# A change to a kernel

A Trainium2 kernel in raw Bass. Each change is traced through the code before it is run; then its result is given, and at the end why.

## The inputs

The reference program's inputs, by name, type and shape:

~~~text
x: float32 [64, 128, 256]
ctx_768: float32 [64, 128, 192]
L0_xattn_w_q: float32 [256, 1024]
L0_xattn_w_k: float32 [192, 1024]
L0_xattn_w_v: float32 [192, 1024]
L0_xattn_w_o: float32 [1024, 256]
L0_xattn_b_o: float32 [256]
L0_ffn_gate: float32 [256, 8]
L0_ffn_W1: float32 [8, 256, 512]
L0_ffn_b1: float32 [8, 512]
L0_ffn_W2: float32 [8, 512, 256]
L0_ffn_b2: float32 [8, 256]
~~~

## The kernel

This version passes the check below. Parts that the changes do not touch are left out, as marked.

~~~python
from contextlib import ExitStack
import numpy as np
import concourse.bass as bass
from concourse import mybir
F32, F32R, I32, BF16 = mybir.dt.float32, mybir.dt.float32r, mybir.dt.int32, mybir.dt.bfloat16
ALU = mybir.AluOpType
ACT = mybir.ActivationFunctionType
AX = mybir.AxisListType
P = 128
HEAD = 64
EPS_LN = 1e-5
GUARD = 1e-12
TOP = 2
BIG = float(1 << 17)
EARLIER, PREV, CUR, NEXT = "earlier", "prev", "cur", "next"
class Signal:
    def __init__(self, sem, events, pairs):
        self.sem, self.events, self.pairs = sem, events, pairs
    def present(self, it):
        last = {EARLIER: self.pairs + 1, PREV: self.pairs, CUR: self.pairs - 1, NEXT: self.pairs - 2}
        first = {EARLIER: 2, PREV: 1, CUR: 0, NEXT: -1}
        return [name for name, of in self.events if first[of] <= it <= last[of]]
    def before(self, it):
        return sum(len(self.present(j)) for j in range(-1, it))
# ... lines 25 to 30 left out
def wait(engine, signal, it, name, back=0):
    value = signal.at(it, name)
    if isinstance(value, int):
        value -= back
        if value > 0:
            engine.wait_ge(signal.sem, value)
    else:
        engine.wait_ge(signal.sem, value - back)
def program(nc, x, ctx, w_q, w_k, w_v, w_o, b_o, gate, W1, b1, W2, b2, out):
    tokens, D = x.shape
    C = ctx.shape[1]
    INNER = w_q.shape[1]
    HEADS = INNER // HEAD
    E, _, H = W1.shape
    PAIRS = tokens // (2 * P)
    HALF = HEADS // 2
    CHUNKS = INNER // P
    SCALE = HEAD ** -0.5
    DC = D // P
# ... lines 50 to 68 stand in the diff
    assert len(A_EVENTS) % A_BANKS == 0
    HI_EVENTS = [e for e in A_EVENTS if e[0][0] in "tqk"]
    UNITS = [(f"u{n}", CUR) for n in range(8)]
    LATE = [("u6", PREV), ("u7", PREV)] + [(f"u{n}", CUR) for n in range(6)]
    NEAR = [("u7", PREV)] + [(f"u{n}", CUR) for n in range(7)]
    LAST = [("u5", PREV), ("u6", PREV), ("u7", PREV)] + [(f"u{n}", CUR) for n in range(5)]
    ex = ExitStack()
    with ex:
        def sem(name):
            return ex.enter_context(nc.semaphore(name))
        def signal(name, events):
            return Signal(sem(name), events, PAIRS)
        psum = [ex.enter_context(nc.psum_tensor(f"bank_{n}", [P, 512], F32))
                for n in ("a0", "a1", "a2", "s0", "s1", "t0", "t1", "v")]
        bank_a, bank_s, bank_t, bank_v = psum[0:3], psum[3:5], psum[5:7], psum[7]
        def sb_in(stack):
            return lambda name, shape, dt=F32: stack.enter_context(nc.sbuf_tensor(name, shape, dt))
        keep = sb_in(ex)
        ident = keep("ident", [P, P])
        before = keep("before", [P, E, E])
        run = keep("run", [P, E])
        region0 = keep("region0", [P, E])
        RAWS = 5
        UNIT = 1024
        STEPS = 4
# ... lines 94 to 105 left out
        with ExitStack() as a:
# ... lines 107 to 123 left out
            xres = sb("xres", [P, 2, D])
# ... lines 125 to 133 left out
            rows = sb("rows", [P, 2, ROW])
# ... lines 135 to 143 left out
            g_neg, g_log, g_exp = small("g_neg"), small("g_log", E), small("g_exp", E)
# ... lines 145 to 150 left out
            slot = sb("slot", [P, 2, 2], I32)
            def wide(t, n):
                return t.rearrange("p (m o) -> p m o", o=1).to_broadcast([P, t.shape[1], n])
            w_hi, w_lo = sem("w_hi"), sem("w_lo")
            zeroed = sem("zeroed")
            x_in, c_in, r_in, x1_out = sem("x_in"), sem("c_in"), sem("r_in"), sem("x1_out")
            sent = sem("sent")
            a_full, a_done = signal("a_full", A_EVENTS), signal("a_done", A_EVENTS)
            a_hi = signal("a_hi", HI_EVENTS)
            s_full, s_low, s_exp = signal("s_full", UNITS), signal("s_low", UNITS), signal("s_exp", UNITS)
# ... lines 161 to 176 stand in the diff
                WEIGHTS.append(([w[P:C, :], w[P:C, :]], d2[:, :], None))
            for c in range(0, CHUNKS, 4):
                WEIGHTS.append(([w_o[c * P:(c + 4) * P, :].rearrange("(c p) d -> p c d", p=P)],
# ... lines 180 to 186 stand in the diff
            stage_more = sb("stage_more", [P, NW - RAWS, 1024])
            def raw_of(n, like=None):
                raw = stage[:, n * UNIT:(n + 1) * UNIT] if n < RAWS else stage_more[:, n - RAWS, :]
# ... lines 190 to 199 left out
            def has(it, of):
                first, last = {EARLIER: (2, PAIRS + 1), PREV: (1, PAIRS), CUR: (0, PAIRS - 1), NEXT: (-1, PAIRS - 2)}[of]
                return not isinstance(it, int) or first <= it <= last
# ... lines 203 to 225 left out
                def body(it):
                    if has(it, NEXT) and not (isinstance(it, int) and it < 0):
                        wait(sp, ln1_step, it - 1, "ln1")
                        wait(sp, a_full, it - 1, "q00")
                        load_x(it)
                    if has(it, PREV):
                        wait(sp, a_done, it, "o1")
                        dst = out[bass.ds((it - 1) * (2 * P), 2 * P), :].rearrange("(b p) d -> p b d", p=P)
                        sp.dma_start(dst, x1[:, :, :]).then_inc(x1_out, 16)
                    if has(it, CUR):
                        src = x[bass.ds(it * (2 * P), 2 * P), :].rearrange("(b p) d -> p b d", p=P)
                        sp.dma_start(xres[:, :, :], src).then_inc(r_in, 16)
# ... lines 238 to 250 left out
            def _(pool):
# ... lines 252 to 263 left out
                pool.iota(expert_no[:, :], [[1, E]], base=0, channel_multiplier=0,
                          allow_small_or_imprecise_dtypes=True).then_inc(made, 1)
                pool.iota(pad[:, :, D], [[P, 2]], base=tokens, channel_multiplier=1,
                          allow_small_or_imprecise_dtypes=True).then_inc(made, 1)
                pool.iota(run[:, :], [[REGION, E]], base=0, channel_multiplier=0,
                          allow_small_or_imprecise_dtypes=True).then_inc(made, 1)
                pool.iota(region0[:, :], [[REGION, E]], base=0, channel_multiplier=0,
                          allow_small_or_imprecise_dtypes=True).then_inc(made, 1)
                pool.wait_ge(made, 15)
                pool.affine_select(out=ident[:, :], in_=ident[:, :], compare_op=ALU.not_equal, fill=1.0,
                                   base=0, pattern=[[-1, P]], channel_multiplier=1).then_inc(made, 1)
                pool.affine_select(out=upper[:, :], in_=upper[:, :], compare_op=ALU.is_ge, fill=1.0,
                                   base=0, pattern=[[-1, P]], channel_multiplier=1).then_inc(made, 1)
                pool.affine_select(out=before[:, :, :], in_=before[:, :, :], compare_op=ALU.is_ge, fill=1.0,
                                   base=0, pattern=[[-1, E], [1, E]], channel_multiplier=0).then_inc(made, 1)
                pool.wait_ge(made, 18)
                def rstd_of(it, k):
                    if k == 0:
                        wait(pool, ln1_step, it, "agg1")
                    else:
                        wait(pool, dve_step, it, "agg2")
                    pool.tensor_tensor(shifted[:, k, :], mean_var[:, k, :, 1], eps[:, :],
                                       ALU.add).then_inc(pool_step.sem, 1)
                    wait(pool, pool_step, it, f"shift{k + 1}")
                    pool.tensor_tensor(rstd[:, k, :], shifted[:, k, :], mhalf[:, :],
                                       ALU.pow).then_inc(pool_step.sem, 1)
                def norm(it, n):
                    wait(pool, s_inv, it + 1 if n == 7 else it, f"u{n}")
                    pool.tensor_tensor(prob[:, n % 4, :, :], prob[:, n % 4, :, :], wide(inv[:, n % 4, :], P),
# ... lines 293 to 321 stand in the diff
                                           bo[:, :].rearrange("p (o d) -> p o d", o=1).to_broadcast([P, 2, D]),
                                           ALU.add).then_inc(pool_step.sem, 1)
                def zero_keys():
                    wait(pool, pool_step, -1, "rstd1")
# ... lines 326 to 330 left out
                pool.dma_start(lists[E * REGION:E * REGION + TILE, :].rearrange("(b p) d -> p b d", p=P),
                               pad[:, :, :]).then_inc(sent, 16)
                iterations(pool, body)
                pool.wait_ge(sent, 64 * PAIRS + 16)
            @block.scalar
            def _(act):
# ... lines 337 to 369 left out
                def hi_out(it, name, n):
                    wait(act, v_full, it, name)
                    c = 4 * (n // 4) + 2 * (n % 2)
                    act.activation(ot[0][:, (n % 4) // 2, c:c + 2, :],
                                   bank_v[:, 0:2 * P].rearrange("p (c q) -> p c q", c=2), ACT.Copy).then_inc(v_hi.sem, 1)
                def body(it):
                    for n in range(8):
                        if isinstance(it, int) and (it, n) in WHEN:
                            prepare(*WHEN[it, n])
                        late, of = LATE[n]
                        if has(it, of):
                            copy_t(it, late, (n - 2) % 8)
                        if has(it, CUR):
                            exps(it, n)
                        for name, o in A_SLOTS[n]:
                            if (name, o) in HI_EVENTS and has(it, o):
# ... lines 386 to 392 stand in the diff
                            last.then_inc(g_exps.sem, 1)
                iterations(act, body)
            @block.vector
            def _(dve):
                def prepare(first, last):
                    for n in range(first, last):
# ... lines 399 to 404 left out
                        dve.tensor_tensor(lo, raw, hi.bitcast(F32), ALU.subtract).then_inc(w_lo, 1)
                done, routes = dve_step.sem, route_step.sem
                steps = (ln1_step.sem, dve_step.sem)
# ... lines 408 to 416 left out
                def second_part(it, name):
# ... lines 418 to 450 left out
                    elif k == 0:
                        base = run[:, :].rearrange("p (o e) -> p o e", o=1).to_broadcast([P, 2, E])
# ... lines 453 to 458 left out
                def low_out(it, name, n):
                    wait(dve, v_hi, it - 1 if n == 5 else it, name)
                    c = 4 * (n // 4) + 2 * (n % 2)
                    dve.tensor_tensor(ot[1][:, (n % 4) // 2, c:c + 2, :],
                                      bank_v[:, 0:2 * P].rearrange("p (c q) -> p c q", c=2),
                                      ot[0][:, (n % 4) // 2, c:c + 2, :].bitcast(F32),
                                      ALU.subtract).then_inc(v_lo.sem, 1)
# ... lines 466 to 472 left out
                def normalise(it, k, src, dst):
                    wait(dve, pool_step, it, f"rstd{k + 1}")
                    for b in range(2):
                        last = dve.tensor_scalar(dst[b], src[:, b, :], mean_var[:, k, b, 0:1], rstd[:, k, b:b + 1],
                                                 ALU.subtract, ALU.mult)
                    last.then_inc(steps[k], 1)
                def gate_scores(it):
# ... lines 480 to 486 stand in the diff
                    last.then_inc(routes, 1)
                    wait(dve, route_step, it, "g_best")
                    dve.scalar_tensor_tensor(g_sum[:, :], g_best[:, :, 0], GUARD, g_best[:, :, 1],
                                             ALU.max, ALU.add).then_inc(routes, 1)
                    for b in range(2):
                        last = dve.max_index(g_where[:, b, :], g_best[:, b, :], g_exp[:, b, :])
                    last.then_inc(routes, 1)
                    wait(dve, route_step, it, "g_sum")
                    dve.reciprocal(g_inv[:, :], g_sum[:, :]).then_inc(routes, 1)
                    wait(dve, route_step, it, "g_where")
                    for b in range(2):
                        each = expert_no[:, :].rearrange("p (o e) -> p o e", o=1).to_broadcast([P, TOP, E])
                        last = dve.tensor_tensor(g_one[:, b, :, :], each, wide(g_where[:, b, 0:TOP], E), ALU.is_equal)
                    last.then_inc(routes, 1)
                    wait(dve, route_step, it, "g_one")
                    dve.tensor_tensor(g_mask[:, :, :], g_one[:, :, 0, :], g_one[:, :, 1, :], ALU.add).then_inc(routes, 1)
                def gate_weights(it):
                    wait(dve, route_step, it, "g_mask")
                    dve.tensor_tensor(g_sel[:, :, :], g_mask[:, :, :], g_exp[:, :, :], ALU.mult).then_inc(routes, 1)
                    wait(dve, route_step, it, "g_sel")
                    dve.tensor_tensor(rows[:, :, D + 1:ROW], g_sel[:, :, :], wide(g_inv[:, :], E),
                                      ALU.mult).then_inc(routes, 1)
                def slots_of(it):
                    wait(dve, a_done, it, "f0")
                    for b in range(2):
                        place = p_pos[:, b, :].rearrange("p (o e) -> p o e", o=1).to_broadcast([P, TOP, E])
                        last = dve.tensor_tensor(p_one[:, b, :, :], g_one[:, b, :, :], place, ALU.mult)
                    last.then_inc(routes, 1)
                    wait(dve, route_step, it, "p_one")
                    dve.tensor_reduce(p_slot[:, :, :], p_one[:, :, :, :], AX.X, ALU.add).then_inc(routes, 1)
                    wait(dve, route_step, it, "p_slot")
                    dve.tensor_copy(slot[:, :, :], p_slot[:, :, :]).then_inc(routes, 1)
                def body(it):
# ... lines 520 to 568 stand in the diff
                def three(dst, stat, move, start, stop):
                    for m, (s, r) in enumerate(((0, 1), (1, 0), (0, 0))):
# ... lines 571 to 576 left out
                        last = pe.transpose(bank_t[n % 2][:, h * P:(h + 1) * P], prob[:, n % 4, h, :], ident[:, :])
                    last.then_inc(t_full.sem, 1)
# ... lines 579 to 585 stand in the diff
                        last = three(bank_s[n % 2][:, k * 2 * P:(k + 1) * 2 * P],
                                     [qt[s][:, g, c, b * P:(b + 1) * P] for s in range(2)],
                                     [kt[s][:, g, b, c, :, :].rearrange("p s k -> p (s k)") for s in range(2)], True, True)
                    last.then_inc(s_full.sem, 1)
# ... lines 590 to 598 stand in the diff
                    before_it = LAST[(n + 2) % 8][0]
                    wait(pe, v_lo, it, before_it)
# ... lines 601 to 607 left out
                def product(it, name):
                    dst = a_bank(it, name)
                    kind, k = name[0], int(name[-1])
                    wait(pe, a_done, it, name, A_BANKS)
# ... lines 612 to 650 left out
                    elif kind == "y":
                        wait(pe, dve_step, it, "ln2")
                        for c in range(DC):
                            last = pe.transpose(dst[:, c * P:(c + 1) * P], rows[:, k, c * P:(c + 1) * P], ident[:, :])
                    elif kind == "l":
                        wait(pe, a_done, it, "y1")
                        for b in range(2):
                            for c in range(DC):
                                last = pe.matmul(dst[:, b * E:(b + 1) * E], yt[:, b, c, :], gate_sb[:, c, :],
                                                 start=c == 0, stop=c == DC - 1)
# ... lines 661 to 670 left out
                def body(it):
                    for n in range(8):
# ... lines 673 to 681 stand in the diff
                            pe.wait_ge(const, 32)
                        late, of = LATE[n]
                        if has(it, of):
                            transposes(it, late, (n - 2) % 8)
                        if has(it, CUR):
# ... lines 687 to 692 stand in the diff
                pe.wait_ge(made, 18)
                iterations(pe, body)
# ... lines 695 to 701 stand in the diff
            b1t = sb("b1t", [P, E * HC])
            b2_all = sb("b2_all", [P, E * D])
            one = lambda name, *shape, dt=F32: sb(name, [1, *shape], dt)
            count = one("count", E)
# ... lines 706 to 710 left out
            expert_f, offset_f, row_f, row_c = (one("expert_f", TILES), one("offset_f", TILES),
                                                one("row_f", TILES), one("row_c", TILES))
# ... lines 713 to 718 stand in the diff
                names = "abc"[:len(shape)]
# ... lines 720 to 722 left out
            ysum = in_stage(UNIT + STEPS * 2 * ROW, STEPS, 2, D)
# ... lines 724 to 730 left out
            bank_x, bank_h, bank_y = psum[0:2], [psum[2:4], psum[4:6]], psum[6:8]
# ... lines 732 to 740 left out
            def wait_split(engine, n):
                who, count = splitter(n)
                engine.wait_ge(stage_lo[who], count)
            stage_hi, stage_lo = sem("stage_hi"), {"dve": sem("stage_lo_dve"), "pool": sem("stage_lo_pool")}
            bias_in, bias_full, bias_done = sem("bias_in"), sem("bias_full"), sem("bias_done")
            table, numbered, padded = sem("table"), sem("numbered"), sem("padded")
            x_tile = [sem(f"x_tile{n}") for n in range(STEPS)]
# ... lines 748 to 762 stand in the diff
                sp.dma_start(b1_rows[:, :], b1.rearrange("e (c p) -> (e c) p", p=P)).then_inc(bias_in, 16)
                sp.dma_start(b2_all[:, :], b2.rearrange("e d -> (e d)").rearrange("(o n) -> o n", o=1)
                             .to_broadcast([P, E * D])).then_inc(bias_in, 16)
                sp.wait_ge(table, 1)
                for e in range(E):
                    end = sp.value_load(end_of[0:1, e:e + 1], min_val=e * REGION, max_val=e * REGION + tokens)
# ... lines 769 to 780 stand in the diff
                        row = sp.value_load(row_of[0:1, bass.ds(j, 1)], min_val=0, max_val=E * REGION)
                        sp.dma_start(xs[:, u, :, :], lists[bass.ds(row, TILE), :].rearrange("(b p) d -> p b d", p=P)
                                     ).then_inc(x_tile[u], 16)
                tiles(sp, body)
            @block.gpsimd
# ... lines 786 to 818 stand in the diff
                    act.wait_ge(stage_in[n % RAWS], 16 * (n // RAWS + 1))
                    act.activation(part_of(n, 0), staged(n, parts), ACT.Copy).then_inc(stage_hi, 1)
                    m = n + RAWS - 2
                    if RAWS <= m < len(STAGED):
                        wait_split(act, n - 2)
                        act.dma_start(staged(m, STAGED[m][2]), STAGED[m][0]).then_inc(stage_in[m % RAWS], 16)
                def x_part(j, u):
                    act.wait_ge(x_full, j + 1)
                    act.activation(xst[0][:, u % 2, :, :], bank_x[u % 2][:, :].rearrange("p (c t) -> p c t", c=DC),
                                   ACT.Copy).then_inc(x_hi, 1)
                def set_weights(j, u):
                    e = act.value_load(weights_of[0:1, bass.ds(j, 1)], min_val=0, max_val=(E - 1) * SPAN)
# ... lines 831 to 836 stand in the diff
                    act.activation(hidt[0][:, u % 2, at, :], hid[:, at, :], ACT.Copy).then_inc(h_hi, 1)
# ... lines 838 to 856 stand in the diff
                    for n in range(first, last):
# ... lines 858 to 863 left out
                def next_step(instruction):
                    instruction.then_inc(table, 1)
                    dve.wait_ge(table, next(t))
                dve.tensor_copy(end_of[:, :], run[0:1, :]).then_inc(table, 1)
# ... lines 868 to 872 left out
                next_step(dve.tensor_tensor(ahead_m[:, :, :], before[0:1, :, :],
                                            tiles_f[:, :].rearrange("p (o f) -> p o f", o=1).to_broadcast([1, E, E]),
                                            ALU.mult))
# ... lines 876 to 882 stand in the diff
                next_step(dve.tensor_reduce(expert_f[:, :], past[:, :, :], AX.X, ALU.add))
                next_step(dve.tensor_scalar(expert_of[:, :], expert_f[:, :], float(E - 1), None, ALU.min))
                next_step(dve.tensor_scalar(weights_of[:, :], expert_f[:, :], float(E - 1), float(SPAN),
                                            ALU.min, ALU.mult))
                next_step(dve.tensor_tensor(past[:, :, :], past[:, :, :], per_tile(jump[:, :]), ALU.mult))
                next_step(dve.tensor_reduce(offset_f[:, :], past[:, :, :], AX.X, ALU.add))
# ... lines 889 to 895 stand in the diff
                def x_part(j, u):
                    dve.wait_ge(x_hi, j + 1)
# ... lines 898 to 904 stand in the diff
                    dve.tensor_copy(number[:, u, :], xs[:, u, :, D]).then_inc(tagged, 1)
# ... lines 906 to 913 left out
                def h_part(j, u, half):
                    dve.wait_ge(h_hi, 2 * j + 1 + half)
                    at = slice(half * HC // 2, (half + 1) * HC // 2)
                    dve.tensor_tensor(hidt[1][:, u % 2, at, :], hid[:, at, :], hidt[0][:, u % 2, at, :].bitcast(F32),
# ... lines 918 to 948 stand in the diff
                    for m, (s, r) in enumerate(((0, 1), (1, 0), (0, 0))):
                        last = pe.matmul(dst, stat[s], move[r], start=start and m == 0, stop=stop and m == 2)
                    return last
                def turn_x(j, u):
                    if isinstance(j, int):
                        pe.wait_ge(x_tile[u], 16 * (j // STEPS + 1))
                    else:
                        pe.wait_ge(x_tile[u], (j - u) * (16 // STEPS) + 16)
# ... lines 957 to 973 left out
                def down(j, u, e):
                    pe.wait_ge(h_lo, 2 * (j + 1))
                    for b in range(2):
                        for c in range(HC):
                            last = three(bank_y[u % 2][:, b * D:(b + 1) * D],
# ... lines 979 to 999 stand in the diff
def kernel(x, ctx_768, L0_xattn_w_q, L0_xattn_w_k, L0_xattn_w_v, L0_xattn_w_o, L0_xattn_b_o, L0_ffn_gate,
# ... lines 1001 to 1004 left out
    B, S, D = x.shape
# ... lines 1006 to 1017 left out
~~~

## The check

Each version is built for the chip and then run in the instruction-level simulator with its race detector on. The run must end, and the outputs must be finite and agree with the reference within bounds. A version can fail by a data race, a semaphore race, a deadlock, NaN or inf, wrong values, a read of memory that it has not written, or a refusal by the build. The simulator fills memory that was never written with NaN and refuses most reads of bytes that still belong to an earlier tile. The race detector takes semaphore waits and drains, with what follows from them, as order. Queue order serves between TensorE's matmuls and transposes, except in the row-tile case below; on another engine it does not order a compute instruction's write after an earlier compute instruction's read, whatever the distance. It also counts as data races, when nothing orders them, two engines on one PSUM bank and 32-partition quadrant, reads included; two matmuls from different row tiles of one tiling mode into one bank and quadrant; and two Pool instructions in which different Q7 cores both read or both write the same 16 partitions, the cores being counted from each operand's start partition. A wait on an engine's compute instruction covers its earlier compute instructions. Most reads of SBUF or PSUM bytes last written under another tensor's name are refused, padding included.

## Change 1, to the kernel above

~~~diff
--- before.py
+++ after.py
@@ -50,19 +50,19 @@
     HC = H // P
     TILE = 2 * P
     REGION = tokens + TILE
-    TILES = TOP * tokens // TILE + E
+    TILES = (TOP * tokens + E * (TILE - 1)) // TILE
     ROW = D + 1 + E
-    assert C == P + HEAD and D == 2 * P and HEADS == 16 and TILES % 2 == 0 and PAIRS >= 4
+    assert C == P + HEAD and D == 2 * P and HEADS == 16 and PAIRS >= 4
     lists = nc.dram_tensor("lists", ((E + 1) * REGION, ROW), F32, kind="Internal").ap()
     A_SLOTS = [
-        [("v00", CUR), ("o0", PREV)],
-        [("q10", CUR), ("k10", CUR), ("f0", EARLIER), ("f1", EARLIER)],
-        [("v01", CUR), ("o1", PREV)],
-        [("q11", CUR), ("k11", CUR), ("v10", CUR)],
-        [("v11", CUR), ("t0", NEXT), ("t1", NEXT)],
-        [("y0", PREV), ("y1", PREV), ("q00", NEXT)],
-        [("k00", NEXT), ("q01", NEXT), ("l0", PREV)],
-        [("k01", NEXT)],
+        [("q10", CUR), ("k10", CUR), ("l0", EARLIER)],
+        [("o0", PREV)],
+        [("k11", CUR), ("q11", CUR)],
+        [("f0", EARLIER), ("f1", EARLIER), ("v10", CUR), ("v11", CUR), ("t0", NEXT), ("t1", NEXT)],
+        [("o1", PREV)],
+        [("q00", NEXT), ("k00", NEXT)],
+        [("q01", NEXT), ("v00", NEXT)],
+        [("y0", PREV), ("y1", PREV), ("k01", NEXT), ("v01", NEXT)],
     ]
     A_EVENTS = [e for slot in A_SLOTS for e in slot]
     A_BANKS = 3
@@ -161,16 +161,14 @@
             s_inv, s_norm = signal("s_inv", NEAR), signal("s_norm", UNITS)
             t_full, t_copy = signal("t_full", LATE), signal("t_copy", LATE)
             v_full, v_hi, v_lo = signal("v_full", LATE), signal("v_hi", LATE), signal("v_lo", LAST)
-            dve_step = signal("dve_step", [(s, PREV) for s in (
-                "bn2_0", "bn2_1", "agg2", "ln2", "g_neg")])
+            dve_step = signal("dve_step", [("g_neg", EARLIER)] + [(s, PREV) for s in ("bn2_0", "bn2_1", "agg2", "ln2")])
             route_step = signal("route_step", [(s, EARLIER) for s in (
                 "g_best", "g_sum", "g_where", "g_inv", "g_one", "g_mask", "g_sel", "g_w", "p_one", "p_slot", "slot")])
             ln1_step = signal("ln1_step", [("bn1_0", NEXT), ("bn1_1", NEXT), ("agg1", NEXT), ("ln1", NEXT)])
             pool_step = signal("pool_step", [
-                ("ids", EARLIER),
-                ("shift1", NEXT), ("rstd1", NEXT), ("shift2", PREV), ("rstd2", PREV), ("xres", CUR)])
+                ("shift1", NEXT), ("rstd1", NEXT), ("ids", EARLIER), ("shift2", PREV), ("rstd2", PREV), ("xres", CUR)])
             routed = signal("routed", [("routed", EARLIER)])
-            g_exps = signal("g_exps", [("g_exp", PREV)])
+            g_exps = signal("g_exps", [("g_exp", EARLIER)])
             WEIGHTS = [([w_q[c * P:(c + 1) * P, :]], wq[0][:, c, :], wq[1][:, c, :]) for c in range(DC)]
             for w, d, d2 in ((w_k, wk, wk2), (w_v, wv, wv2)):
                 WEIGHTS.append(([w[0:P, :]], d[0][:, :], d[1][:, :]))
@@ -180,7 +178,7 @@
                                 wo[0][:, c:c + 4, :], wo[1][:, c:c + 4, :]))
             NW = len(WEIGHTS)
             Q_READY, K_READY, V_READY = DC, DC + 2, DC + 4
-            WHEN = {(-1, 4): (0, Q_READY), (-1, 5): (Q_READY, K_READY), (-1, 7): (K_READY, V_READY),
+            WHEN = {(-1, 4): (0, Q_READY), (-1, 5): (Q_READY, K_READY), (-1, 6): (K_READY, V_READY),
                     (0, 4): (V_READY, NW)}
             assert INNER == 4 * D == 1024
             w_raw = [sem(f"w_raw{n}") for n in range(NW)]
@@ -293,29 +291,29 @@
                                        ALU.mult).then_inc(s_norm.sem, 1)
                 def body(it):
                     for n in range(8):
-                        if n == 2 and has(it, NEXT):
+                        if n == 1 and has(it, NEXT):
                             rstd_of(it, 0)
                             if isinstance(it, int) and it == -1:
                                 zero_keys()
                                 pool.wait_ge(const, 32)
-                        if n == 3 and has(it, PREV):
-                            rstd_of(it, 1)
-                        if n == 1 and has(it, EARLIER):
+                        if n == 3 and has(it, EARLIER):
                             pool.wait_ge(sent, (it - 2) * 64 + 16)
                             pool.tensor_tensor(rows[:, :, D], rows[:, :, D], step_id[:, :],
                                                ALU.add).then_inc(pool_step.sem, 1)
-                        if has(it, CUR):
-                            norm(it, n)
-                        if n == 2 and has(it, EARLIER):
+                        if n == 5 and has(it, PREV):
+                            rstd_of(it, 1)
+                        if n == 4 and has(it, EARLIER):
                             wait(pool, route_step, it, "slot")
                             wait(pool, pool_step, it, "ids")
                             pool.tensor_tensor(spare[:, 1:2], spare[:, 0:1], spare[:, 0:1],
                                                ALU.mult).then_inc(routed.sem, 1)
-                        if n in (2, 3) and has(it, EARLIER):
+                        if n in (4, 5) and has(it, EARLIER):
                             for k in range(TOP):
                                 pool.indirect_dma_start(
-                                    lists, bass.IndirectOffsetOnAxis(ap=slot[:, n - 2, k:k + 1], axis=0),
-                                    rows[:, n - 2, :], None).then_inc(sent, 16)
+                                    lists, bass.IndirectOffsetOnAxis(ap=slot[:, n - 4, k:k + 1], axis=0),
+                                    rows[:, n - 4, :], None).then_inc(sent, 16)
+                        if has(it, CUR):
+                            norm(it, n)
                     if has(it, CUR):
                         pool.wait_ge(r_in, (it + 1) * 16)
                         pool.tensor_tensor(xres[:, :, :], xres[:, :, :],
@@ -386,7 +384,7 @@
                                 hi_part(it, name)
                         if has(it, of):
                             hi_out(it, late, (n - 2) % 8)
-                        if n == 7 and has(it, PREV):
+                        if n == 1 and has(it, EARLIER):
                             wait(act, dve_step, it, "g_neg")
                             for b in range(2):
                                 last = act.activation(g_exp[:, b, :], g_log[:, b, :], ACT.Exp, bias=g_neg[:, b:b + 1])
@@ -480,7 +478,7 @@
                     wait(dve, a_done, it, "l0")
                     dve.tensor_reduce(g_neg[:, :], g_log[:, :, :], AX.X, ALU.max, negate=True).then_inc(done, 1)
                 def gate_top(it):
-                    wait(dve, g_exps, it - 1, "g_exp")
+                    wait(dve, g_exps, it, "g_exp")
                     dve.tensor_copy(g_turn[:, :], g_exp[:, :, 0])
                     for b in range(2):
                         last = dve.max(g_best[:, b, :], g_exp[:, b, :])
@@ -520,49 +518,43 @@
                     for n in range(8):
                         if isinstance(it, int) and (it, n) in WHEN:
                             prepare(*WHEN[it, n])
-                        name, of = LAST[n]
-                        if has(it, of) and n in (0, 2):
-                            low_out(it, name, (n - 3) % 8)
                         if has(it, CUR):
                             lowest(it, n)
-                        name, of = LAST[n]
-                        if has(it, of) and n not in (0, 2):
-                            low_out(it, name, (n - 3) % 8)
-                        if n == 2 and has(it, NEXT):
+                        if n == 1 and has(it, NEXT):
                             wait(dve, ln1_step, it, "bn1_1")
-                        if n == 3 and has(it, PREV):
+                        if n == 5 and has(it, PREV):
                             after_step(it, "bn2_1")
                         name, of = NEAR[n]
                         if has(it, of):
                             inverse(it, name, (n - 1) % 8)
-                        if n == 2 and has(it, NEXT):
+                        if n == 1 and has(it, NEXT):
                             aggregate(0)
-                        if n == 3 and has(it, PREV):
+                        if n == 5 and has(it, PREV):
                             aggregate(1)
-                        if n == 1 and has(it, PREV):
-                            second_part(it, "o0")
-                        if n == 7 and has(it, PREV):
-                            second_part(it, "l0")
+                        name, of = LAST[n]
+                        if has(it, of):
+                            low_out(it, name, (n - 3) % 8)
+                        if n == 1 and has(it, EARLIER):
+                            gate_top(it)
+                            gate_weights(it)
+                        for name, of in A_SLOTS[n]:
+                            if has(it, of):
+                                second_part(it, name)
+                        if n == 0 and has(it, EARLIER):
                             gate_scores(it)
-                        if n == 1 and has(it, NEXT):
+                        if n == 0 and has(it, NEXT):
                             dve.wait_ge(x_in, (it + 2) * 16)
                             statistics(0, xin)
-                        if n == 3 and has(it, NEXT):
+                        if n == 2 and has(it, NEXT):
                             normalise(it, 0, xin, [xn[:, 0, :], xn[:, 1, :]])
-                        for name, of in A_SLOTS[n]:
-                            if has(it, of) and name not in ("o0", "l0"):
-                                second_part(it, name)
-                        if n == 2 and has(it, PREV):
+                        if n == 3 and has(it, EARLIER):
+                            slots_of(it)
+                        if n == 4 and has(it, PREV):
                             wait(dve, a_done, it, "o1")
                             statistics(1, x1)
-                        if n == 4 and has(it, PREV):
+                        if n == 6 and has(it, PREV):
                             dve.wait_ge(sent, (it - 1) * 64 + 16)
                             normalise(it, 1, x1, [rows[:, b, 0:D] for b in range(2)])
-                        if n == 0 and has(it, EARLIER):
-                            gate_top(it)
-                            gate_weights(it)
-                        if n == 1 and has(it, EARLIER):
-                            slots_of(it)
                 iterations(dve, body)
             @block.tensor
             def _(pe):
@@ -579,7 +571,7 @@
                 def scores(it, n):
                     g, b = n // 4, (n % 4) // 2
                     if n % 4 < 2:
-                        wait(pe, a_done, it if g else it - 1, f"k{g}{n % 4}")
+                        wait(pe, a_done, it if g else it - 1, "q11" if n == 5 else f"k{g}{n % 4}")
                     wait(pe, s_exp, it, f"u{n}", 2)
                     for k in range(2):
                         c = 2 * (n % 2) + k
@@ -590,9 +582,9 @@
                 def values(it, name, n):
                     g, b = n // 4, (n % 4) // 2
                     if g == 0:
-                        wait(pe, a_done, it, f"v0{b}")
+                        wait(pe, a_done, it - 1, f"v0{b}")
                     elif n < 6:
-                        wait(pe, a_done, it, "v10")
+                        wait(pe, a_done, it, f"v1{b}")
                     else:
                         wait(pe, a_done, it - 1, "v11")
                     wait(pe, t_copy, it, name)
@@ -673,9 +665,8 @@
                         if isinstance(it, int) and it == -1 and n == 5:
                             pe.wait_ge(w_lo, Q_READY)
                         if isinstance(it, int) and it == -1 and n == 6:
-                            pe.wait_ge(w_lo, K_READY)
+                            pe.wait_ge(w_lo, V_READY)
                         if isinstance(it, int) and it == 0 and n == 0:
-                            pe.wait_ge(w_lo, V_READY)
                             pe.wait_ge(zeroed, 4)
                         if isinstance(it, int) and it == 1 and n == 0:
                             pe.wait_ge(w_lo, NW)
@@ -687,6 +678,8 @@
                             scores(it, n)
                         for name, o in A_SLOTS[n]:
                             if has(it, o):
+                                if isinstance(it, int) and it == -1 and name == "k00":
+                                    pe.wait_ge(w_lo, K_READY)
                                 product(it, name)
                         if has(it, of):
                             values(it, late, (n - 2) % 8)
@@ -695,7 +688,8 @@
         with ExitStack() as stack:
             sb = sb_in(stack)
             SPAN = DC * H
-            assert TILES % STEPS == 0 and SPAN == HC * D == 1024 and RAWS == 5 and E * HC <= P
+            FULL = (TILES - 1) // STEPS * STEPS
+            assert 1 < TILES - FULL <= STEPS and SPAN == HC * D == 1024 and RAWS == 5 and E * HC <= P
             w1 = [sb(f"w1_{s}", [P, E * SPAN], F32R) for s in "hl"]
             w2 = [sb(f"w2_{s}", [P, E * SPAN], F32R) for s in "hl"]
             b1_rows = sb("b1_rows", [E * HC, P])
@@ -713,6 +707,8 @@
             expert_of = one("expert_of", TILES, dt=I32)
             weights_of = one("weights_of", TILES, dt=I32)
             row_of = one("row_of", TILES, dt=I32)
+            opens, laps, need_of = one("opens", TILES), one("laps", TILES), one("need_of", TILES, dt=I32)
+            half_no = one("half_no", 1 + (TILES + 1) // 2 * 2)
             end_of = one("end_of", E, dt=I32)
             def in_stage(first, *shape):
                 view = stage[:, first:first + int(np.prod(shape))]
@@ -748,15 +744,21 @@
             x_full, x_hi, x_lo, tagged = sem("x_full"), sem("x_hi"), sem("x_lo"), sem("tagged")
             w_set, turned = sem("w_set"), sem("turned")
             h_full, h_relu, h_hi, h_lo = sem("h_full"), sem("h_relu"), sem("h_hi"), sem("h_lo")
-            y_full, y_biased, y_weighted, added = sem("y_full"), sem("y_biased"), sem("y_weighted"), sem("added")
+            y_full, y_scaled, y_ready = sem("y_full"), sem("y_scaled"), sem("y_ready")
+            added = [sem(f"added{k}") for k in range(2)]
             def due(engine, s, value):
                 if not isinstance(value, int) or value > 0:
                     engine.wait_ge(s, value)
+            def landed_from(engine, j, u):
+                if not isinstance(j, int) or j >= STEPS:
+                    engine.wait_ge(added[u % 2], (j - u) * 16 + (u // 2 + 1 - STEPS // 2) * 32)
             def tiles(engine, body):
-                body(0, False)
-                with engine.Fori(1, TILES // STEPS - 1) as it:
-                    body(it * STEPS, False)
-                body(TILES - STEPS, True)
+                body(0, STEPS)
+                with engine.Fori(1, FULL // STEPS) as it:
+                    body(it * STEPS, STEPS)
+                body(FULL, TILES - FULL)
+            def present(j):
+                return not isinstance(j, int) or j < TILES
             block = stack.enter_context(nc.Block())
             @block.sync
             def _(sp):
@@ -769,12 +771,12 @@
                     sp.dma_start(lists[bass.ds(end, TILE), :].rearrange("(b p) d -> p b d", p=P),
                                  pad[:, :, :]).then_inc(padded, 16)
                 sp.wait_ge(padded, 16 * E)
-                sp.wait_ge(table, 18)
+                sp.wait_ge(table, 21)
                 for n in range(len(STAGED)):
                     if n + RAWS >= len(STAGED) and n % RAWS in (1, 2, 3):
                         wait_split(sp, n)
-                def body(j0, last):
-                    for u in range(STEPS):
+                def body(j0, count):
+                    for u in range(count):
                         j = j0 + u
                         due(sp, x_full, j + 1 - STEPS)
                         due(sp, tagged, j + 1 - STEPS)
@@ -786,33 +788,33 @@
             def _(pool):
                 pool.iota(tile_no[:, :], [[1, TILES]], base=0, channel_multiplier=0,
                           allow_small_or_imprecise_dtypes=True).then_inc(numbered, 1)
+                pool.iota(half_no[:, 1:], [[1, (TILES + 1) // 2], [0, 2]], base=0, channel_multiplier=0,
+                          allow_small_or_imprecise_dtypes=True).then_inc(numbered, 1)
                 pool.memset(turn[:, :], 0.0).then_inc(turned, 1)
                 for n in range(len(STAGED)):
                     if splitter(n)[0] == "pool":
                         pool.wait_ge(stage_hi, n + 1)
                         pool.tensor_tensor(part_of(n, 1), staged(n, STAGED[n][2]), part_of(n, 0).bitcast(F32),
                                            ALU.subtract).then_inc(stage_lo["pool"], 1)
-                def weigh(j, u):
-                    pool.wait_ge(y_biased, j + 1)
-                    for b in range(2):
-                        pool.tensor_tensor(ysum[:, u, b, :], ysum[:, u, b, :],
-                                           tag[:, u, b:b + 1].to_broadcast([P, D]), ALU.mult).then_inc(y_weighted, 1)
                 def add(j, u):
+                    if not isinstance(j, int) or j > 1:
+                        pool.wait_ge(added[u % 2], (j - u) * 16 + u // 2 * 32)
+                    if not isinstance(j, int) or j > 0:
+                        landed = pool.value_load(need_of[0:1, bass.ds(j, 1)], min_val=32, max_val=16 * TILES)
+                        pool.wait_ge(added[(u + 1) % 2], landed)
                     pool.wait_ge(turned, j + 1)
-                    pool.wait_ge(y_weighted, 2 * (j + 1))
-                    due(pool, added, j * 32)
+                    pool.wait_ge(y_ready, j + 1)
                     pool.tensor_tensor(turn[:, 1:2], turn[:, 0:1], turn[:, 0:1], ALU.mult).then_inc(turned, 1)
                     for b in range(2):
                         pool.indirect_dma_start(out, bass.IndirectOffsetOnAxis(ap=number[:, u, b:b + 1], axis=0),
-                                                ysum[:, u, b, :], None, compute_op=ALU.add).then_inc(added, 16)
-                def body(j0, last):
-                    for u in range(STEPS):
-                        weigh(j0 + u, u)
-                        if u > 0 or not isinstance(j0, int) or j0 > 0:
-                            add(j0 + u - 1, (u - 1) % STEPS)
+                                                ysum[:, u, b, :], None, compute_op=ALU.add).then_inc(added[u % 2], 16)
+                def body(j0, count):
+                    for u in range(count):
+                        add(j0 + u, u)
+                pool.wait_ge(table, 21)
                 tiles(pool, body)
-                add(TILES - 1, STEPS - 1)
-                pool.wait_ge(added, 32 * TILES)
+                for k in range(2):
+                    pool.wait_ge(added[k], (TILES + 1 - k) // 2 * 32)
             @block.scalar
             def _(act):
                 for n, (_, _, parts) in enumerate(STAGED):
@@ -831,6 +833,14 @@
                     for s in range(2):
                         act.activation(wst[s][u % 2], w1[s][:, bass.ds(e, SPAN)].bitcast(F32), ACT.Copy)
                     act.activation(bst[:, u % 2, :], b1t[:, bass.ds(e // (SPAN // HC), HC)], ACT.Copy).then_inc(w_set, 1)
+                def weigh(j, u):
+                    act.wait_ge(tagged, j + 1)
+                    act.wait_ge(y_full, j + 1)
+                    landed_from(act, j, u)
+                    for b in range(2):
+                        last = act.activation(ysum[:, u, b, :], bank_y[u % 2][:, b * D:(b + 1) * D], ACT.Copy,
+                                              scale=tag[:, u, b:b + 1])
+                    last.then_inc(y_scaled, 1)
                 def h_part(j, u, half):
                     act.wait_ge(h_relu, 2 * j + 1 + half)
                     at = slice(half * HC // 2, (half + 1) * HC // 2)
@@ -838,19 +848,22 @@
                 for n in range(len(STAGED) - RAWS, len(STAGED)):
                     wait_split(act, n)
                 act.wait_ge(bias_done, 1)
-                act.wait_ge(table, 18)
-                def body(j0, last):
+                act.wait_ge(table, 21)
+                def body(j0, count):
                     if isinstance(j0, int) and j0 == 0:
                         for u in range(2):
                             x_part(u, u)
                             set_weights(u, u)
-                    for u in range(STEPS):
+                    for u in range(count):
                         h_part(j0 + u, u, 0)
                         h_part(j0 + u, u, 1)
-                        if not last or u < STEPS - 2:
+                        if u > 0 or not isinstance(j0, int) or j0 > 0:
+                            weigh(j0 + u - 1, (u - 1) % STEPS)
+                        if present(j0 + u + 2):
                             x_part(j0 + u + 2, u)
                             set_weights(j0 + u + 2, u)
                 tiles(act, body)
+                weigh(TILES - 1, (TILES - 1) % STEPS)
             @block.vector
             def _(dve):
                 def split(first, last):
@@ -876,7 +889,7 @@
                 next_step(dve.tensor_reduce(ahead[:, :], ahead_m[:, :, :], AX.X, ALU.add))
                 next_step(dve.tensor_tensor(upto[:, :], ahead[:, :], tiles_f[:, :], ALU.add))
                 next_step(dve.tensor_scalar(jump[:, :], tiles_f[:, :], -float(TILE), float(REGION), ALU.mult, ALU.add))
-                dve.wait_ge(numbered, 1)
+                dve.wait_ge(numbered, 2)
                 per_tile = lambda v: v.rearrange("p (o e) -> p o e", o=1).to_broadcast([1, TILES, E])
                 next_step(dve.tensor_tensor(past[:, :, :], tile_no[:, :].rearrange("p (j o) -> p j o", o=1)
                                             .to_broadcast([1, TILES, E]), per_tile(upto[:, :]), ALU.is_ge))
@@ -889,7 +902,10 @@
                 next_step(dve.scalar_tensor_tensor(row_f[:, :], tile_no[:, :], float(TILE), offset_f[:, :],
                                                    ALU.mult, ALU.add))
                 next_step(dve.tensor_scalar(row_c[:, :], row_f[:, :], float(E * REGION), None, ALU.min))
-                dve.tensor_copy(row_of[:, :], row_c[:, :]).then_inc(table, 1)
+                next_step(dve.tensor_copy(row_of[:, :], row_c[:, :]))
+                next_step(dve.tensor_tensor(opens[:, 1:TILES], expert_f[:, 1:TILES], expert_of[:, 0:TILES - 1], ALU.is_gt))
+                next_step(dve.tensor_tensor(laps[:, 1:TILES], opens[:, 1:TILES], half_no[:, 1:TILES], ALU.add))
+                dve.tensor_scalar(need_of[:, 1:TILES], laps[:, 1:TILES], 1.0, 32.0, ALU.max, ALU.mult).then_inc(table, 1)
                 split(RAWS, len(STAGED))
                 dve.wait_ge(bias_full, 1)
                 dve.tensor_copy(b1t[:, :], bank_y[0][:, 0:E * HC]).then_inc(bias_done, 1)
@@ -898,7 +914,7 @@
                     dve.tensor_tensor(xst[1][:, u % 2, :, :], bank_x[u % 2][:, :].rearrange("p (c t) -> p c t", c=DC),
                                       xst[0][:, u % 2, :, :].bitcast(F32), ALU.subtract).then_inc(x_lo, 1)
                 def tags(j, u):
-                    due(dve, added, (j + 1 - STEPS) * 32)
+                    landed_from(dve, j, u)
                     dve.wait_ge(x_full, j + 1)
                     e = dve.value_load(expert_of[0:1, bass.ds(j, 1)], min_val=0, max_val=E - 1)
                     dve.tensor_copy(tag[:, u, :], xs[:, u, :, bass.ds(e + (D + 1), 1)].rearrange("p b o -> p (b o)"))
@@ -918,31 +934,30 @@
                                       ALU.subtract).then_inc(h_lo, 1)
                 def bias2(j, u):
                     e = dve.value_load(expert_of[0:1, bass.ds(j, 1)], min_val=0, max_val=E - 1)
-                    dve.wait_ge(y_full, j + 1)
-                    due(dve, added, (j + 1 - STEPS) * 32)
+                    dve.wait_ge(y_scaled, j + 1)
                     for b in range(2):
-                        last = dve.tensor_tensor(ysum[:, u, b, :], bank_y[u % 2][:, b * D:(b + 1) * D],
-                                                 b2_all[:, bass.ds(e * D, D)], ALU.add)
-                    last.then_inc(y_biased, 1)
+                        last = dve.scalar_tensor_tensor(ysum[:, u, b, :], b2_all[:, bass.ds(e * D, D)],
+                                                        tag[:, u, b:b + 1], ysum[:, u, b, :], ALU.mult, ALU.add)
+                    last.then_inc(y_ready, 1)
                 dve.wait_ge(bias_in, 32)
                 for n in range(len(STAGED) - 3, len(STAGED)):
                     wait_split(dve, n)
-                def body(j0, last):
+                def body(j0, count):
                     if isinstance(j0, int) and j0 == 0:
                         x_part(0, 0)
                         x_part(1, 1)
-                    for u in range(STEPS):
+                    for u in range(count):
                         relu(j0 + u, u, 0)
                         relu(j0 + u, u, 1)
                         h_part(j0 + u, u, 0)
                         h_part(j0 + u, u, 1)
-                        if not last or u < STEPS - 2:
+                        if present(j0 + u + 2):
                             x_part(j0 + u + 2, u)
                         tags(j0 + u, u)
                         if u > 0 or not isinstance(j0, int) or j0 > 0:
                             bias2(j0 + u - 1, (u - 1) % STEPS)
                 tiles(dve, body)
-                bias2(TILES - 1, STEPS - 1)
+                bias2(TILES - 1, (TILES - 1) % STEPS)
             @block.tensor
             def _(pe):
                 def three(dst, stat, move, start, stop):
@@ -979,21 +994,21 @@
                                          [hidt[s][:, u % 2, c, b * P:(b + 1) * P] for s in range(2)],
                                          [w2[s][:, bass.ds(e + c * D, D)] for s in range(2)], c == 0, c == HC - 1)
                     last.then_inc(y_full, 1)
-                def body(j0, last):
+                def body(j0, count):
                     if isinstance(j0, int) and j0 == 0:
                         turn_x(0, 0)
                         turn_x(1, 1)
                         up(0, 0)
-                    for u in range(STEPS):
+                    for u in range(count):
                         e = place(j0 + u)
-                        if not last or u < STEPS - 2:
+                        if present(j0 + u + 2):
                             turn_x(j0 + u + 2, (u + 2) % STEPS)
-                        if not last or u < STEPS - 1:
+                        if present(j0 + u + 1):
                             up(j0 + u + 1, (u + 1) % STEPS)
                         down(j0 + u, u, e)
                 pe.wait_ge(bias_in, 32)
                 pe.transpose(bank_y[0][:, 0:E * HC], b1_rows[:, :], ident[0:E * HC, 0:E * HC]).then_inc(bias_full, 1)
-                pe.wait_ge(table, 18)
+                pe.wait_ge(table, 21)
                 for n in range(len(STAGED) - 3, len(STAGED)):
                     wait_split(pe, n)
                 tiles(pe, body)
~~~

### Trace

1. The diff, hunk by hunk.
 - Setup: TILES loses its slack tile, and A_SLOTS is reordered. `l0` goes from PREV in slot 6 to EARLIER in slot 0; `v00`, `v01` go to NEXT; `f0`, `f1` go to slot 3.
 - Signals: `g_neg` and `g_exp` become EARLIER; `ids` follows `rstd1`; WHEN moves one weight split to (-1, 6).
 - Pool, phase A: rstd at n 1 and 5, ids at 3, scatters of `rows` at 4 and 5, `norm` last.
 - Act: `g_exp` at n 1, EARLIER. `gate_top` waits on it at `it`.
 - DVE body: `low_out`, gates, statistics and normalise move; `second_part` runs for every name in slot order.
 - PE: `scores` and `values` waits and the weight waits change.
 - Phase B: FULL, `opens`, `laps`, `need_of`, `half_no`; two `added` semaphores; `weigh` moves to Act reading bank_y; `bias2` uses scalar_tensor_tensor; table 18 becomes 21; the last group is short.

2. TILES. The old asserts need TILES divisible by 4. As tokens is a multiple of 256, the new value is the old one less 1, so 4m+3. FULL is 4m, and 3 tiles remain, within `1 < TILES - FULL <= STEPS`. The Fori runs 1 to m as before. The bound is also right: the sum of ceilings is at most (2·tokens + 255E)//256.

3. A bank rotation. The events number 3+1+2+6+1+2+2+4 = 21, a multiple of 3. `product` waits for the event three back, and `o0` (4th) waits for `q10` (1st), which DVE evacuates in slot 0. The body of `a_bank` is left out; it receives `it`.

4. Do q and k arrive before use? `scores` n=4 waits for `k10`, which follows `q10`. n=5 waits for `q11`, which follows `k11`. n=0 and 1 wait for `k00` and `k01` of it-1, each after its q. Group 0 is rewritten in slots 5 to 7, after scores 0 to 3. This holds.

5. Are the v buffers reused too early? Units 0 to 3 wait for `v0b` at it-1, where NEXT made pair it. `v00` in slot 6 follows `values` of u3 in slot 5 in TensorE order, and its evacuation waits for that product. `v10` and `v11` in slot 3 follow u6 and u7 (slots 0 and 1). Units 4 and 5 have b=0 and wait for `v10`; 6 and 7 wait for it-1 `v11`. All closed.

6. `ot`: `o0` in slot 1 reads before `values` u0 in slot 2. `o1` in slot 4 is issued before `values` u2 in the same slot, because products precede values. The hi_out writes wait for v_full, so the reads are over.

7. Signal order against issue order. Pool issues shift1, rstd1 (n 1), ids (3), shift2, rstd2 (5), xres: the list agrees. DVE increments g_neg in slot 0, bn2 in 4, agg2 in 5, ln2 in 6: it agrees. The route steps occupy slots 1 and 3 in list order.

8. `sent`. Ids at it=2 waits for 16 (the pad copy). Normalise in slot 6 waits for (it-1)·64+16, which is 80 at it=2, after four scatters. These are full totals of everything issued, so no partial DMA count meets them; the Trainium skill's DMA page says only the full increment means that the data landed.

9. The moved `l0`: does each wait of its chain name the right iteration? The producer is `y1`, still ("y1", PREV), now in slot 7: iteration it makes `yt` of pair it-1. The consumer ("l0", EARLIER) in slot 0 treats pair it-2, whose `yt` came in iteration it-1. The unchanged PE line reads
 `elif kind == "l": wait(pe, a_done, it, "y1")`.
 No hunk touches it. Before the change both were PREV in one iteration, `y1` in slot 5 and `l0` in slot 6, so `it` was right. Now it names `y1` of the same iteration, position 19 of 21, while `l0` is position 3.

10. Numbers for it=2, the first iteration with EARLIER. PAIRS >= 4, so all 21 events are present. Let B be the a_done total before it=2. PE issues `q10` (B+1) and `k10` (B+2), then before `l0` waits for a_done >= B+19. DVE can raise a_done only with `second_part`, which needs the PE products. After `q10` and `k10` it stands at B+2, and DVE's `second_part(it, "l0")` waits for the product that PE has not issued.

11. Can anything else raise a_done? `a_full` for `o0` onward comes from PE behind the same queue position, and DVE evacuates in slot order. `y1` itself is issued by PE in slot 7, behind the wait. Nothing can lift the count by 17 more. Might `at` (left out) subtract an iteration? It already serves `wait(pe, a_done, it - 1, ...)` in `scores` and `values`, where the caller picks the iteration. `back` defaults to 0 here. The wait is unsatisfiable on every schedule, also in a rolled iteration, where the same offset applies.

12. Might the build refuse first because `y1` is absent at it=PAIRS+1? `values` at it=0 in slot 2 asks v_lo for `u7`, a PREV event absent there, in the passing code. An absent name is therefore accepted.

13. Phase B semaphores. `half_no[j]` is (j-1)//2. With `opens` 1, need_of is 32·((j-1)//2+1), all other-parity tiles; with 0 it leaves out tile j-1 except where the floor of 32 applies. Tile j-1 was issued only after j-3 landed, so no increment of j-1 is needed to reach the lower value. Trailing tiles have expert_f = E above expert_of = E-1, so pad rows stay serialised. The maximum 64m+32 is under 16·TILES = 64m+48. Final waits are (2m+2)·32 and (2m+1)·32, correct.

14. bank_y. Act reads tile j, DVE `bias2(j)` waits y_scaled, its later h_part(j+2) raises h_lo, and `down(j+2)` waits for that. The bank is ordered. `tag` is covered by `tagged`, `ysum` by `landed_from`; j=4 waits for 32, tile 0. (b2·tag)+(y·tag) equals the former weighting. The start value of `t` for the table steps is left out.

15. Weighing. Phase B and the buffer moves close on printed lines. The `l0` wait is certain and occurs in the third real iteration, before phase B starts. No earlier race was found. The forecast is a hang: PE waits for `y1` of the iteration that it has itself yet to issue.

Verdict before the run: it deadlocks (chance of passing: 4 in 100).

### Result

The version deadlocked.

~~~text
DeadlockException: Deadlock detected!
simulate(): machine quiescent with 26 timeline(s) still parked — deadlock:
  Core 0: DVE waits for PE, PE waits for DVE.
  The program has branches, so an instruction said to be still to come may never run.
  Core 0: DVE is stuck at I-1161 (TensorCopy, kernel.py:448): a_full (Sem115) is 42 and must be >= 43. PE I-2373 (Matmul
~~~

## Trying a fix

Steps 9 to 11 found it: PE's `l0` waits for `y1` of its own iteration. The 42 is `k10` at it=2 (8+14+18 earlier events, plus two); DVE needs `l0`, 43. PE's part is cut. The `y1` wait must name `it - 1`; the other printed gate waits agree.

~~~diff
--- before.py
+++ after.py
@@ -646,5 +646,5 @@
                             last = pe.transpose(dst[:, c * P:(c + 1) * P], rows[:, k, c * P:(c + 1) * P], ident[:, :])
                     elif kind == "l":
-                        wait(pe, a_done, it, "y1")
+                        wait(pe, a_done, it - 1, "y1")
                         for b in range(2):
                             for c in range(DC):
~~~

`yt` of pair it-2 is complete at `y1` of iteration it-1, which PE issued and DVE can evacuate before `l0`. At it=PAIRS+1 the wait names iteration PAIRS, where `y1` is present. `yt` is rewritten only in slot 7, after DVE has awaited `l0`. The risk is a second fault that the hang hid, in the later gate steps or phase B, where left-out lines matter; the printed counts close there, so a pass is likely. Chance of passing: 84 in 100.

The patched version passed the check.

The run confirms the cause and shows that the hang hid no second fault that the check can see; the patched version was not run on a chip. The patch cures the fault: PE still waits for the `y1` that filled `yt`, now one iteration back, and the change gives up none of its reordering or overlap. Hunks such as the phase B semaphores passed only together with the rest.

## Why change 1 failed

The rule: a wait holds up the work behind it in its engine's queue, so it must not need an event that depends on that work. A chip would hang too: the Trainium skill's page "Debugging Trainium Hangs" lists unsatisfiable semaphore waits as a cause.

The trace in hindsight. Step 9 decided it by setting the unedited wait beside the moved event, and steps 10 and 11 carried it to the stall. Step 11 rests partly on the left-out `at`, and the stall in the first iteration with EARLIER bears that reading out. Step 12 inferred that an absent name is accepted; the version did build and run, which agrees. Step 3 leaves `a_bank` unseen and step 14 leaves the start of `t` unseen; the patched version, with only the `l0` wait altered, met no fault there in the simulator. The failing run did not reach the phase B accounts in steps 13 and 14; the run of the patched version did, without a fault.

To carry over. When a pipelined event is moved relative to its producer, in slot or in iteration, check every wait in its handler, edited or not, for the iteration it names, and compare that producer's position in the waiting engine's own queue with the waiter's.
